# A change to a kernel

A Trainium2 kernel in raw Bass. Each change is traced through the code before it is run; then its result is given, and at the end why.

## The inputs

From the reference program:

~~~python
kernel_name = 'mk_macaron_d2_jaxref_r8_69f16f'
~~~

The reference program's inputs, by name, type and shape:

~~~text
L0_attn_x: float32 [16, 256, 128]
L0_attn_w_qkv: float32 [384, 128]
L0_attn_w_proj: float32 [128, 128]
L0_ffn_W_r: float32 [128, 128]
L0_ffn_W_k: float32 [128, 128]
L0_ffn_W_v: float32 [128, 128]
L0_ffn_mu_r: float32 [128]
L0_ffn_mu_k: float32 [128]
L1_attn_Wq: float32 [128, 128]
L1_attn_bq: float32 [128]
L1_attn_Wk: float32 [128, 128]
L1_attn_Wv: float32 [128, 128]
L1_attn_bv: float32 [128]
L1_attn_Wo: float32 [128, 128]
L1_attn_bo: float32 [128]
L1_attn_lna_w: float32 [128]
L1_attn_lnb_w: float32 [128]
L1_attn_lnc_w: float32 [8]
L1_attn_lnd_w: float32 [8]
L1_attn_lq_w: float32 [8, 8]
L1_attn_lq_b: float32 [8]
L1_attn_lk_w: float32 [8, 8]
L1_attn_lk_b: float32 [8]
L1_attn_lv_w: float32 [8, 8]
L1_attn_lv_b: float32 [8]
L1_attn_threshold: float32 []
L1_attn_temp_base: float32 []
L1_attn_factor: float32 []
L1_ffn_Wr: float32 [128, 8]
L1_ffn_br: float32 [8]
L1_ffn_W1: float32 [8, 128, 256]
L1_ffn_b1: float32 [8, 256]
L1_ffn_W2: float32 [8, 256, 128]
L1_ffn_b2: float32 [8, 128]
~~~

## The kernel

This version passes the check below. Parts that the changes do not touch are left out, as marked.

~~~python
from contextlib import ExitStack
import numpy as np
import concourse.bass as bass
from concourse import mybir
F32 = mybir.dt.float32
BF16 = mybir.dt.bfloat16
I32 = mybir.dt.int32
ALU = mybir.AluOpType
ACT = mybir.ActivationFunctionType
AX = mybir.AxisListType
P = 128
B, T, C = 16, 256, 128
H, HD = 16, 8
NT = T // P
EXP, HID = 8, 256
NF = HID // P
GB = 2
GT = GB * NT
NG = B // GB
HG = 4
VW = 32
MIN_SIZE, MAX_ITER = 64, 3
# ... lines 23 to 30 left out
SC = HD ** -0.25
INV_SQRT = HD ** -0.5
ROWS_QK = 9 * HD
ROW_WIN = ROWS_QK
ROW_MAX = ROWS_QK + 1
ROWS_P1 = ROWS_QK + 1
ROWS_P2 = ROW_MAX + 6
# ... lines 38 to 40 left out
W_Q0, W_K0, W_V0, W_P0, W_R, W_K, W_V, W_Q1, W_O1, W_K1, W_V1 = range(11)
def macaron_kernel(nc, a, out):
    ctx = ExitStack()
    with ctx:
# ... lines 45 to 49 left out
        def sem(name):
            if name not in made:
                made[name] = ctx.enter_context(nc.semaphore(name))
            return made[name]
# ... lines 54 to 63 left out
        w_t = sb("w_t", [P, 11, C])
        w1 = sb("w1", [P, EXP, HID])
        w2 = sb("w2", [P, EXP * NF, C])
        wr = sb("wr", [P, EXP])
        b2 = sb("b2", [EXP, C])
        b1_nat = sb("b1_nat", [EXP * NF, P])
        b1_t = sb("b1_t", [P, EXP * NF])
        cols = sb("cols", [P, 8])
        MU_R, MU_K, LNA, LNB, BV, THR, TMP, FAC = range(8)
        rows = sb("rows", [P, 7, C])
        R_BQ, R_BO, R_LQ, R_LK, R_LV, R_LNC, R_LND = range(7)
        per_head = sb("per_head", [P, 5, HD])
        v_bias = sb("v_bias", [P, C])
        br_row = sb("br_row", [P, EXP])
        head_w = sb("head_w", [P, 3, HD])
        block_w = sb("block_w", [P, 3, C])
        block_mask = sb("block_mask", [P, H, HD])
        bv_rep = sb("bv_rep", [P, P])
        ident = sb("ident", [P, P])
        ident_b = sb("ident_b", [P, P], BF16)
        ones = sb("ones", [P, P])
        ones_b = sb("ones_b", [P, T], BF16)
# ... lines 86 to 89 left out
        pos_row = sb("pos_row", [P, T])
        pos_col = sb("pos_col", [P, NT])
        tri = sb("tri", [P, EXP, EXP])
        st = sb("st", [P, GT, 6])
        mv = sb("mv", [P, GT, 2])
        lnv = sb("lnv", [P, GT])
        rstd = sb("rstd", [P, GT])
# ... lines 97 to 115 left out
        behind = sb("behind", [P, P])
        head_sum = sb("head_sum", [P, H], BF16)
# ... lines 118 to 128 left out
        hvar = sb("hvar", [P, GT * H])
        hln = sb("hln", [P, GT * H])
        hrs = sb("hrs", [P, GT * H])
        q_st = [sb(f"q_st{p}", [P, H, T], BF16) for p in range(2)]
        k_st = [sb(f"k_st{p}", [P, H, T], BF16) for p in range(2)]
# ... lines 134 to 138 left out
        ml_parts = sb("ml_parts", [2 * H, 3, T], BF16)
        e_buf = [sb(f"e_buf{g}", [P, HG, 2 * T]) for g in range(2)]
        w_nat = e_buf[1].rearrange("p a (b c) -> p (a b) c", c=C)
# ... lines 142 to 156 left out
        DIFF, LIM, DONE, KEEP, CW, UP, DN, GUP, GDN, T0, T1, NW, BND = range(13)
        temps = sb("temps", [P, 5, MAX_ITER])
        TEMP, T_POS, T_SAFE, T_LN, Q_SC = range(5)
# ... lines 160 to 176 left out
        gate_t = e_buf[1][0:EXP, NF + 1, :]
        q_chan = y_t[:, 1:1 + T]
        q_nrm = y[:, 0:NT, :].rearrange("p t (d h) -> p t d h", d=HD)
        ps_q = pb("ps_q", [P, 2, 512])
# ... lines 181 to 187 stand in the diff
        scr_k = nc.dram_tensor("scr_k", (B, 3 * PLANE), BF16, kind="Internal").ap()
        scr_m = nc.dram_tensor("scr_m", (2, 3, 2 * H * T), BF16, kind="Internal").ap()
        def key_plane(b, j):
            return scr_k[b].rearrange("(d j n) -> j d n", d=HD, j=3)[j]
        def on_all(src, dims):
            return bass.AP(src.tensor, 0, [[0, P]] + dims)
        def col(j):
# ... lines 195 to 202 stand in the diff
            if isinstance(j, int):
                return (n + by, (j + by) % B) if n + by < LAST else None
# ... lines 205 to 233 left out
        def mix1(f):
            return place(mix_order, 1, f, (2, -5))
        def mix2(b):
            return place(mix_order, 2, b, (2, 6))
        def norm1(f):
            return place(norm_order, 1, f, (3, -6))
        def norm2(f):
            return place(norm_order, 2, f, (3, -1))
# ... lines 242 to 244 left out
        def redo_causal(eng, general):
            eng.wait_ge(sem("setup_vector"), 5)
# ... lines 247 to 260 left out
            with eng.Else():
                general()
# ... lines 263 to 308 stand in the diff
                sp.dma_start(q_st[p][0:ROWS_QK, :, :].rearrange("r h t -> r (h t)"),
                             bass.AP(scr_q.tensor, p * 3 * PLANE, [[H * T, 3 * HD], [0, 3], [1, H * T]]))\
                  .then_inc(landed, 16)
            def key_rows(p, b, landed):
                for i in range(3):
                    sp.dma_start(k_st[p][24 * i:24 * i + 24, :, :].rearrange("r h t -> r (h t)"),
# ... lines 315 to 331 left out
            def max_rows(n, p):
# ... lines 333 to 344 stand in the diff
                    for j in range(3):
                        sp.dma_start(key_plane(g * GB + u, j), parts[:, u, j, :]).then_inc(sem("K_out"), 16)
            def fast_operands(f, b, p, half):
                sp.wait_ge(sem("fast_parts"), f + 1)
                hold()
                sp.dma_start(bass.AP(scr_q.tensor, p * 3 * PLANE, [[T, C], [PLANE, 3], [1, T]]),
# ... lines 351 to 357 left out
            def window_rows(it):
                sp.wait_ge(sem("window_ready"), it)
# ... lines 360 to 366 stand in the diff
                fast_operands(1, 1, 1, B // 2)
                key_parts(NG - 1)
# ... lines 369 to 375 left out
            def general_focus():
                key_parts(NG - 1)
                sp.wait_ge(sem("K_out"), (NG + 1) * 48 * GB)
                base = general_base(sp)
# ... lines 380 to 406 left out
                key_rows(p, f, sem(f"fast_operands_in_{p}"))
            def causal_round(n, p, half):
# ... lines 409 to 423 stand in the diff
                        max_rows(i * 2 + p, p)
            redo_causal(sp, general_causal)
            with sp.Fori(0, NG - 1) as g:
                key_parts(g)
            any_path(sp, fast_focus, general_focus)
            with sp.Fori(0, NG) as g:
# ... lines 430 to 438 stand in the diff
            def const(ins):
                ins.then_inc(sem("consts"), 1)
                done[0] += 1
                pool.wait_ge(sem("consts"), done[0])
            def select(t, op, fill, base, pattern, step):
                const(pool.affine_select(out=t, in_=t, compare_op=op, fill=fill, base=base, pattern=pattern,
                                         channel_multiplier=step))
# ... lines 446 to 455 left out
            for p in range(2):
                const(pool.memset(v_st[p][:, :, :, :], 0.0))
                const(pool.memset(v_st[p][:, :, :, HD:HD + 1], 1.0))
            select(ident_b[:, :], ALU.not_equal, 1.0, 0, [[-1, P]], 1)
            select(mask_q[:, :], ALU.is_ge, MASKED, 0, [[0, 2], [-1, P]], 1)
            select(mask_k[:, :], ALU.is_ge, MASKED, 0, [[0, 2], [1, P]], -1)
# ... lines 462 to 478 stand in the diff
                pool.wait_ge(sem("T_ytc"), l + 1)
                pool.tensor_tensor(dy[:, :], y_t[:, 1:T + 1], y_t[:, 0:T], ALU.subtract).then_inc(sem("F_dy"), 1)
            def mix_square(i):
                pool.wait_ge(sem("F_kr"), i + 1)
                pool.tensor_tensor(ka[:, :], kr[:, :], kr[:, :], ALU.mult).then_inc(sem("F_ka"), 1)
            def mix_gate(i):
                pool.wait_ge(sem("F_ln"), i * 2 + 2)
                pool.tensor_tensor(er[:, :], er[:, :], rec[:, :], ALU.add).then_inc(sem("F_sum"), 1)
            def mix_add(i, b):
                pool.wait_ge(sem("F_gated"), i + 1)
                hold()
                pool.tensor_tensor(x[:, b, :], x[:, b, :], gated[:, :], ALU.add).then_inc(sem("F_x"), 1)
            def ffn(i, l, b):
                mix_step(i, l)
                mix_square(i)
                mix_gate(i)
                mix_add(i, b)
# ... lines 496 to 509 left out
            def causal_parts(f):
                pool.wait_ge(sem("part_hi"), f + 1)
                pool.tensor_tensor(rest[:, :, :], qk32[:, :, :], parts[:, :, 0, :], ALU.subtract)\
                    .then_inc(sem("part_rest"), 1)
                pool.wait_ge(sem("part_rest"), f + 1)
                hold()
                pool.tensor_copy(parts[:, :, 1, :], rest[:, :, :]).then_inc(sem("part_mid"), 1)
            def causal_last_parts(f):
                pool.wait_ge(sem("part_mid"), f + 1)
                pool.tensor_tensor(parts[:, :, 2, :], rest[:, :, :], parts[:, :, 1, :], ALU.subtract)\
                    .then_inc(sem("parts_ready"), 1)
            def causal_values(n, p):
                if not isinstance(n, int) or n >= 2:
                    pool.wait_ge(sem("fast_values"), (n - 1) * NGV + 2)
                pool.wait_ge(sem("G_vc"), n + 1 + 1)
                hold()
                pool.tensor_copy(v_st[p][:, :, :, 0:HD], v_tok[:, :, :, :]).then_inc(sem("fast_v"), 1)
            def causal_keep(n, hp):
# ... lines 528 to 531 left out
                pool.affine_select(out=e, in_=e, compare_op=ALU.is_ge, fill=0.0, base=0,
                                   pattern=[[0, 2], [0, 2], [1, P]], channel_multiplier=-1)\
                    .then_inc(sem("causal_kept"), 1)
            def causal_round(n, p, half):
# ... lines 536 to 556 left out
                if second:
                    mix_square(mix2(n - 2))
                    mix_gate(mix2(n - 2))
                causal_keep(n, 6)
                if after:
                    causal_values(n + 1, 1 - p)
                causal_keep(n, 7)
# ... lines 564 to 579 stand in the diff
            ffn(mix2(B - 1), norm3(B - 1), B - 1)
            def general_causal():
                with pool.Fori(0, B // 2) as i:
                    for p in range(2):
                        n = i * 2 + p
                        ffn(n * 2 + MIXES, n * 3 + NORMS, n)
# ... lines 586 to 667 left out
            def general_focus():
                key_parts(NG - 1)
                base = general_base(pool)
# ... lines 671 to 678 left out
        def _(act):
            act.preload_act_table_set("natural_log_exp_and_others")
            act.wait_ge(sem("consts"), FIRST_CONSTS)
# ... lines 682 to 688 left out
            def token_norm(l, mv, lnv, rstd):
                rsqrt("T", l, NT, mv[:, 0:NT, 1], lnv[:, 0:NT], rstd[:, 0:NT])
            def ffn_tokens(i, l, bank):
                act.wait_ge(sem("T_yt"), l + 1)
                if not isinstance(i, int) or i:
                    act.wait_ge(sem("F_mix"), i * 2)
                copy(y_t[:, 1:T + 1], MIX_BANK[bank][:, 0:T]).then_inc(sem("T_ytc"), 1)
            def ffn_hidden(i, bank):
                act.wait_ge(sem("F_rk"), i + 1)
                if not isinstance(i, int) or i:
                    act.wait_ge(sem("F_gated"), i)
# ... lines 700 to 707 left out
            def ffn_sigmoid(i):
                act.wait_ge(sem("F_sum"), i + 1)
                act.activation(rec[:, :], er[:, :], ACT.Exp, scale=-1.0).then_inc(sem("F_rec"), 1)
            def ffn(i, l):
                token_norm(l, mv, lnv, rstd)
                ffn_tokens(i, l, 0)
                ffn_hidden(i, 0)
                ffn_sigmoid(i)
# ... lines 716 to 762 left out
            def normed_tokens(f):
                act.wait_ge(sem("T_yt"), norm2(f) + 1)
                copy(z_t[:, 0:T], ps_m[:, 0, 0:T]).then_inc(sem("T_ytc"), 1)
# ... lines 766 to 775 left out
            def causal_values(f):
                act.wait_ge(sem("G_v"), f + 1)
                if not isinstance(f, int) or f >= 1:
                    act.wait_ge(sem("fast_v"), f)
                copy(v_tok[:, :, :, :].rearrange("p t h d -> p (t h d)"), ps_m[:, 0, 0:T]).then_inc(sem("G_vc"), 1)
# ... lines 781 to 880 left out
            def key_parts(g):
                act.wait_ge(sem("K_nt"), g + 1)
                act.wait_ge(sem("K_out"), g * 48 * GB + 48 * GB)
                src = ps_m[:, 1, :].rearrange("p (b t) -> p b t", b=GB)
# ... lines 885 to 920 left out
            def pair_exps(n, hp):
# ... lines 922 to 925 left out
                act.activation(e_buf[g % 2][:, hp * 2 % HG:hp * 2 % HG + 2, :], (ps_q, ps_k)[hp % 2][:, :, :],
                               ACT.Exp).then_inc(sem("fast_exp"), 1)
# ... lines 928 to 950 left out
            def general_focus():
# ... lines 952 to 957 left out
                base = general_base(act)
# ... lines 959 to 971 left out
            for k in range(3):
                act.wait_ge(sem("setup_tensor"), k + 1)
                for j in range(4 * k, min(4 * k + 4, 9)):
                    src = SQUARES[k][:, (j % 4) * P:(j % 4 + 1) * P]
                    dst = w_t[:, j, :]
                    if j in (W_Q0, W_K0):
                        src = src.rearrange("p (h d) -> p h d", h=H)
                        dst = dst.rearrange("p (d h) -> p h d", h=H)
                    if j == W_Q1:
                        last = act.activation(dst, src, ACT.Copy, scale=col(LNA))
# ... lines 982 to 1017 stand in the diff
            ffn_tokens(mix2(B - 2), norm3(B - 2), 1)
            ffn_hidden(mix2(B - 2), 1)
            ffn_sigmoid(mix2(B - 2))
            causal_out(B - 1)
            token_norm(norm3(B - 1), mv_k, lnv_k, rstd_k)
# ... lines 1023 to 1043 left out
        def _(pe):
# ... lines 1045 to 1047 left out
            def tokens_t(pre, n, src, dst, tiles):
                pe.wait_ge(named(pre, "_y"), before(pre, "_y") + n * tiles + tiles)
                for t in range(tiles):
                    last = tr(dst[:, t * P:(t + 1) * P], src[:, t, :])
                last.then_inc(named(pre, "_yt"), 1)
            def ffn_hidden(i, bank):
                pe.wait_ge(sem("F_mix"), i * 2 + 2)
                bank = MIX_BANK[bank]
                for t in range(NT):
                    mm(bank[:, T + t * P:T + (t + 1) * P], xr[:, t * P:(t + 1) * P], w_t[:, W_R, :],
                       start=True, stop=True)
                mm(bank[:, 0:T], w_t[:, W_K, :], xk[:, :], start=True, stop=True).then_inc(sem("F_rk"), 1)
            def ffn_out(i, bank):
# ... lines 1061 to 1066 left out
            def ffn(i, l):
                tokens_t("T", l, y, ps_m[:, 0, :], NT)
                ffn_hidden(i, 0)
                ffn_out(i, 0)
            def causal_front(n, l):
# ... lines 1072 to 1074 left out
                mm(ps_m[:, 1, T:2 * T], w_t[:, W_K0, :], z_t[:, 0:T], start=True, stop=True).then_inc(sem("G_qk"), 1)
# ... lines 1076 to 1079 left out
            def queries_keys(f):
                pe.wait_ge(sem("T_ytc"), norm2(f) + 1)
                mm(ps_m[:, 0, 0:T], w_t[:, W_Q0, :], z_t[:, 0:T], start=True, stop=True)
                mm(ps_m[:, 0, T:2 * T], w_t[:, W_K0, :], z_t[:, 0:T], start=True, stop=True).then_inc(sem("G_qk"), 1)
            def values_front(f):
                pe.wait_ge(sem("qk32"), f * 2 + 2)
                for t in range(NT):
                    last = mm(ps_m[:, 0, t * P:(t + 1) * P], z_t[:, t * P:(t + 1) * P], w_t[:, W_V0, :],
                              start=True, stop=True)
                last.then_inc(sem("G_v"), 1)
            def squared_lengths(f):
# ... lines 1091 to 1093 left out
                elif not isinstance(f, int) or f >= 4:
                    pe.wait_ge(sem("F_gated"), mix2(f - 4) + 1)
                elif f == 3:
                    pe.wait_ge(sem("qk_longest"), f)
                mm(ps_o[0:H, 1, :], head_sum[:, :], squares[:, :], start=True, stop=True).then_inc(sem("qk_lengths"), 1)
# ... lines 1099 to 1119 left out
            def causal_values(n, p, g):
# ... lines 1121 to 1165 left out
            def causal_round(n, p, half):
                before, first, second, ahead = within(n, 1, B), within(n, 0, B - 4), within(n, 2, B), within(n, 0, B - 3)
                b = n - 1
                for hp in range(HP):
# ... lines 1170 to 1177 left out
                            pe.wait_ge(sem("G_vc"), n + 2 + 1 if ahead else B)
# ... lines 1179 to 1190 left out
                    elif hp == 3:
                        if second:
                            if within(n, 0, B - 2):
                                pe.wait_ge(sem("qk_longest"), n + 2)
                            else:
                                pe.wait_ge(sem("F_gated"), mix2(n - 3) + 1)
# ... lines 1197 to 1203 left out
                    elif hp == 5:
                        if before:
                            causal_project(b)
                        if ahead:
                            if first:
                                pe.wait_ge(sem("F_gated"), mix1(n + 3) + 1)
                            else:
                                pe.wait_ge(sem("G_vc"), n + 2 + 1)
# ... lines 1212 to 1220 left out
                    elif hp == 7:
                        if ahead:
                            values_front(n + 2)
                        if isinstance(n, int) and n == B - 2:
                            pe.wait_ge(sem("loaded"), n_loads)
# ... lines 1226 to 1266 left out
            def products(n, p, causal):
                q, k, v = q_st[p], k_st[p], v_st[p]
                def value_sums(g):
# ... lines 1270 to 1276 left out
                    for kt in range(NT):
                        for j in range(HG):
# ... lines 1279 to 1284 left out
                                          stop=False, tile_position=(0, VW * j))
                            else:
# ... lines 1287 to 1293 stand in the diff
                    o = ps_k[:, h % 2, :]
                    if causal:
                        mm(o[:, 0:2 * P], ident_b[:, :], mask_k[:, :], start=True, stop=False, skip_group_check=True)
                        mm(o[:, 0:P], k[0:ROWS_P2, h, P:2 * P], q[0:ROWS_P2, h, P:2 * P], start=False, stop=False,
# ... lines 1298 to 1358 left out
            def hidden(m, u, e):
                for f in range(NF):
                    j = e * NF + f
                    pe.wait_ge(sem("M_relu"), m * EXP * NF + j + 1)
# ... lines 1363 to 1365 left out
            def outputs(m, e):
                pe.wait_ge(sem("M_relu"), m * EXP * NF + e * NF + NF + 4)
                pe.wait_ge(sem("M_comb"), m * EXP + e + 1)
# ... lines 1369 to 1503 left out
            def change_sum(it, bank):
                pe.wait_ge(sem("d_total"), it + 1)
                mm(ps_m[:, bank, 0:1], ones[:, :], dtot[:, :], start=True, stop=True).then_inc(sem("d_sum"), 1)
# ... lines 1507 to 1572 left out
            def general_focus():
# ... lines 1574 to 1576 left out
                key_values(NG - 1)
                key_heads(NG - 1)
# ... lines 1579 to 1585 stand in the diff
                            n = base + it * B + b
                            focus_front(it * B + b)
# ... lines 1588 to 1594 left out
                        change_sum(it, 0)
# ... lines 1596 to 1602 stand in the diff
                last.then_inc(sem("setup_tensor"), 1)
            pe.sem_inc(sem("operands_free"), 2)
            pe.sem_inc(sem("values_done"), 2)
            pe.sem_inc(sem("M_out"), 2)
            pe.sem_inc(sem("fast_values"), 2)
# ... lines 1608 to 1639 stand in the diff
            causal_values(B - 1, 1, NGV - 1)
            pe.wait_ge(sem("F_gated"), mix2(B - 3) + 1)
            tokens_t("T", norm3(B - 2), y_b, MIX_BANK[1], NT)
# ... lines 1643 to 1648 left out
            pe.wait_ge(sem("setup_vector"), 4)
            mm(ps_m[:, 0, 0:1], ones[:, :], safe[:, 0:1], start=True, stop=True).then_inc(sem("setup_tensor"), 1)
            pe.wait_ge(sem("F_gated"), mix2(B - 2) + 1)
# ... lines 1652 to 1674 left out
        def _(dve):
            tt, ts, stt, red = dve.tensor_tensor, dve.tensor_scalar, dve.scalar_tensor_tensor, dve.tensor_reduce
            class Steps:
                def __init__(self, name, base, per):
                    self.sem, self.base, self.per, self.k = sem(name), base, per, 0
# ... lines 1680 to 1682 left out
                def wait(self):
                    dve.wait_ge(self.sem, self.base + self.k)
# ... lines 1685 to 1689 left out
            def ln_stats(pre, n, src, tiles, st, mv):
                for t in range(tiles):
                    dve.bn_stats(st[:, t, :], src(t)).then_inc(named(pre, "_st"), 1)
                dve.wait_ge(named(pre, "_st"), before(pre, "_st") + n * tiles + tiles)
                hold()
                for t in range(tiles):
                    dve.bn_aggr(mv[:, t, :], st[:, t, :]).then_inc(named(pre, "_mom"), 1)
# ... lines 1697 to 1708 left out
            def mix_inputs(i):
                dve.wait_ge(sem("F_dy"), i + 1)
                stt(xr[:, :], dy[:, :], col(MU_R), y_t[:, 0:T], ALU.mult, ALU.add).then_inc(sem("F_mix"), 1)
                stt(xk[:, :], dy[:, :], col(MU_K), y_t[:, 0:T], ALU.mult, ALU.add).then_inc(sem("F_mix"), 1)
            def mix_gated(i, bank):
                dve.wait_ge(sem("F_v"), i + 1)
                dve.wait_ge(sem("F_rec"), i + 1)
                dve.wait_ge(sem("F_x"), i + 1)
                stt(gated[:, :], MIX_BANK[bank][:, 0:T], 0.5, rec[:, :], ALU.mult, ALU.mult).then_inc(sem("F_gated"), 1)
            def ffn(i, l, b):
                hold()
                layernorm("T", l, of_x(b), of(y), NT)
                mix_inputs(i)
                mix_gated(i, 0)
                dve.wait_ge(sem("F_x"), i + 1 + 1)
# ... lines 1724 to 1730 left out
            def longest(f):
                dve.wait_ge(sem("qk_lengths"), f + 1)
                hold()
                red(qk_max[:, f, :], ps_o[0:H, 1, :].rearrange("p (s t) -> p s t", s=2), AX.X, ALU.max)\
                    .then_inc(sem("qk_longest"), 1)
# ... lines 1736 to 1782 left out
            def front_norm(f):
                hold()
                ln_stats("T", norm1(f), of_x(f), NT, st, mv)
            def front_normed(f):
                dve.wait_ge(sem("T_yt"), norm2(f - 2) + 1)
                ln_apply("T", norm1(f), of_x(f), of(y), NT, mv, rstd)
            def middle_norm(f):
                dve.wait_ge(sem("F_x"), mix1(f) + 1 + 1)
                hold()
                ln_stats("T", norm2(f), of_x(f), NT, st, mv)
            def middle_normed(f, last):
                dve.wait_ge(sem("T_yt"), last + 1)
                ln_apply("T", norm2(f), of_x(f), of(y), NT, mv, rstd)
# ... lines 1796 to 1801 left out
            def causal_round(n, p, half):
# ... lines 1803 to 1834 left out
                if ahead:
                    middle_normed(n + 2, norm1(n + 3) if first else norm2(n + 1))
                row_maxima(n, 5)
                if before:
                    causal_add(b)
# ... lines 1840 to 1845 stand in the diff
                all_maxima(n)
                if second:
                    mix_gated(mix2(n - 2), 1)
# ... lines 1849 to 1852 left out
            def maxima(n, causal):
# ... lines 1854 to 1862 left out
                if causal:
                    dve.wait_ge(sem("max_done"), n * H + H + 2)
                    ts(ml[:, :, 0, :], nmax[:, :, :], -CLIP, CLIP, ALU.max, ALU.min).then_inc(sem("ml_m"), 1)
# ... lines 1866 to 1875 left out
            def causal_back(n, b):
# ... lines 1877 to 1904 left out
                dve.nop().then_inc(sem("A_o"), 1)
# ... lines 1906 to 2267 left out
            def general_focus():
# ... lines 2269 to 2278 left out
                base = general_base(dve)
# ... lines 2280 to 2297 left out
            def link(ins):
                ins.then_inc(sem("control"), 1)
                step_at[0] += 1
                dve.wait_ge(sem("control"), step_at[0])
            def temperatures():
# ... lines 2303 to 2309 left out
                dve.nop().then_inc(sem("setup_vector"), 1)
                dve.wait_ge(sem("setup_scalar"), 7)
# ... lines 2312 to 2318 left out
                dve.nop().then_inc(sem("path_ready"), 1)
# ... lines 2320 to 2332 left out
            def changes():
                link(red(dtot[:, :], dsum[:, :], AX.X, ALU.add))
                dve.nop().then_inc(sem("d_total"), 1)
            def control(it, bank, fast):
# ... lines 2337 to 2343 left out
                if fast:
                    link(ts(in_win[:, :], pos_col[:, :], c1(CW), None, ALU.is_lt))
                    dve.nop().then_inc(sem("window_ready"), 1)
                else:
                    link(ts(win_row[:, :], pos_row[:, :], c1(CW), MASKED, ALU.is_ge, ALU.mult))
                    dve.nop().then_inc(sem("window_ready"), 1)
                    link(ts(in_win[:, :], pos_col[:, :], c1(CW), None, ALU.is_lt))
                if it:
                    link(ts(c1(LIM), c1(DIFF), col(FAC), col(THR), ALU.mult, ALU.add))
                    link(tt(c1(DONE), c1(DIFF), c1(LIM), ALU.is_lt))
                    link(ts(c1(KEEP), c1(DONE), -1.0, 1.0, ALU.mult, ALU.add))
            dve.sem_inc(sem("max_done"), 2)
            dve.sem_inc(sem("clamp_done"), 2)
            dve.sem_inc(sem("K_hi"), 1)
# ... lines 2358 to 2403 stand in the diff
            dve.sem_inc(sem("fast_o_read"), 1)
            causal_steps(dve, causal_round)
            back_normed(B - 2)
            mix_inputs(mix2(B - 2))
# ... lines 2408 to 2421 left out
            dve.nop().then_inc(sem("setup_vector"), 1)
            causal_add(B - 1)
            back_norm(B - 1)
            dve.wait_ge(sem("setup_tensor"), 8)
            link(ts(c1(T0), ps_m[:, 0, 0:1], float(P) - 0.5, None, ALU.is_lt))
            link(dve.tensor_copy(redo[:, :], c1(T0)))
            dve.nop().then_inc(sem("setup_vector"), 1)
# ... lines 2429 to 2432 left out
            def general_causal():
                dve.wait_ge(sem("loaded"), n_loads + 16)
# ... lines 2435 to 2477 left out
~~~

## The check

Each version is built for the chip and then run in the instruction-level simulator with its race detector on. The run must end, and the outputs must be finite and agree with the reference within bounds. A version can fail by a data race, a semaphore race, a deadlock, NaN or inf, wrong values, a read of memory that it has not written, or a refusal by the build. The simulator fills memory that was never written with NaN and refuses most reads of bytes that still belong to an earlier tile. The race detector takes semaphore waits and drains, with what follows from them, as order. Queue order serves between TensorE's matmuls and transposes, except in the row-tile case below; on another engine it does not order a compute instruction's write after an earlier compute instruction's read, whatever the distance. It also counts as data races, when nothing orders them, two engines on one PSUM bank and 32-partition quadrant, reads included; two matmuls from different row tiles of one tiling mode into one bank and quadrant; and two Pool instructions in which different Q7 cores both read or both write the same 16 partitions, the cores being counted from each operand's start partition. A wait on an engine's compute instruction covers its earlier compute instructions. Most reads of SBUF or PSUM bytes last written under another tensor's name are refused, padding included.

## Change 1, to the kernel above

~~~diff
--- before.py
+++ after.py
@@ -181,7 +181,7 @@
         ps_k = pb("ps_k", [P, 2, 512])
         ps_o = pb("ps_o", [P, 2, 512])
         ps_m = pb("ps_m", [P, 2, 512])
-        MIX_BANK = [ps_m[:, 0, :], ps_o[:, 1, :], ps_k[:, 1, :]]
+        MIX_BANK = [ps_m[:, 0, :], ps_o[:, 1, :], ps_k[:, 1, :], ps_o[:, 0, :]]
         SQUARES = [ps_m[:, 1, :], ps_k[:, 1, :], ps_o[:, 0, :]]
         BACK_BANK = [ps_m[:, 1, :], ps_k[:, 1, :]]
         scr_q = nc.dram_tensor("scr_q", (2, 3, PLANE), BF16, kind="Internal").ap()
@@ -195,8 +195,9 @@
             return cols[:, j:j + 1]
         def c1(j):
             return ctl[:, j:j + 1]
-        SETUP_DMAS, lots = [], []
+        LOTS = {}
         CONSTS = 41
+        MASK_CONSTS = CONSTS - HD
         FIRST_CONSTS = 3
         LAST = MAX_ITER * B
         def follow(n, j, by):
@@ -263,46 +264,48 @@
         block = ctx.enter_context(nc.Block())
         @block.sync
         def _(sp):
-            loads = sem("loaded")
-            def load(dst, src):
-                sp.dma_start(dst, src).then_inc(loads, 16)
-                SETUP_DMAS.append(1)
-            load(w_nat[:, 0:3, :], a["L0_attn_w_qkv"].rearrange("(s o) c -> o s c", s=3))
-            for j, name in ((3, "L0_attn_w_proj"), (4, "L0_ffn_W_r"), (5, "L0_ffn_W_k"), (6, "L0_ffn_W_v"),
+            def load(lot, dst, src):
+                sp.dma_start(dst, src).then_inc(sem(lot), 16)
+                LOTS[lot] = LOTS.get(lot, 0) + 16
+            def load_x(lot, b0, b1):
+                load(lot, x[:, b0:b1, :].rearrange("p b (t c) -> p (b t) c", c=C),
+                     a["L0_attn_x"].rearrange("b (t p) c -> p (b t) c", p=P)[:, b0 * NT:b1 * NT, :])
+            load("weights_in_max_in", w_nat[:, 0:3, :], a["L0_attn_w_qkv"].rearrange("(s o) c -> o s c", s=3))
+            load_x("weights_in_max_in", 0, 1)
+            for j, name in ((4, "L0_ffn_W_r"), (5, "L0_ffn_W_k"), (6, "L0_ffn_W_v"), (3, "L0_attn_w_proj"),
                             (7, "L1_attn_Wq"), (8, "L1_attn_Wo")):
-                load(w_nat[:, j, :], a[name])
-            load(x[:, :, :].rearrange("p b (t c) -> p (b t) c", c=C),
-                 a["L0_attn_x"].rearrange("b (t p) c -> p (b t) c", p=P))
+                load("weights_in_max_in", w_nat[:, j, :], a[name])
             for j, name in ((MU_R, "L0_ffn_mu_r"), (MU_K, "L0_ffn_mu_k"), (LNA, "L1_attn_lna_w")):
-                load(col(j), a[name].rearrange("(p o) -> p o", o=1))
-            lots.append(16 * len(SETUP_DMAS))
-            sp.wait_ge(loads, lots[0])
-            for j, name in ((9, "L1_attn_Wk"), (10, "L1_attn_Wv")):
-                load(w_nat[:, j, :], a[name])
+                load("weights_in_max_in", col(j), a[name].rearrange("(p o) -> p o", o=1))
+            load_x("near_x_in_stored", 1, 4)
             for j, name in enumerate(("L1_attn_lq_w", "L1_attn_lk_w", "L1_attn_lv_w")):
-                load(head_w[:, j, :], bass.AP(a[name].tensor, 0, [[0, H], [HD, HD], [1, HD]]))
-            load(b1_nat[:, :], a["L1_ffn_b1"].rearrange("e (t p) -> (e t) p", p=P))
-            for j, name in ((LNB, "L1_attn_lnb_w"), (BV, "L1_attn_bv")):
-                load(col(j), a[name].rearrange("(p o) -> p o", o=1))
-            for j, name in ((THR, "L1_attn_threshold"), (TMP, "L1_attn_temp_base"), (FAC, "L1_attn_factor")):
-                load(col(j), on_all(a[name], [[1, 1]]))
-            for j, name in ((R_BQ, "L1_attn_bq"), (R_BO, "L1_attn_bo")):
-                load(rows[:, j, :], on_all(a[name], [[1, C]]))
+                load("vectors_in_max_out", head_w[:, j, :], bass.AP(a[name].tensor, 0, [[0, H], [HD, HD], [1, HD]]))
             for j, name in ((R_LQ, "L1_attn_lq_b"), (R_LK, "L1_attn_lk_b"), (R_LV, "L1_attn_lv_b"),
                             (R_LNC, "L1_attn_lnc_w"), (R_LND, "L1_attn_lnd_w")):
-                load(per_head[:, j - R_LQ, :], on_all(a[name], [[1, HD]]))
-            load(br_row[:, :], on_all(a["L1_ffn_br"], [[1, EXP]]))
-            load(wr[:, :], a["L1_ffn_Wr"])
-            load(b2[:, :], a["L1_ffn_b2"])
-            lots.append(16 * len(SETUP_DMAS))
-            sp.wait_ge(loads, lots[1])
-            load(w1[:, :, :], a["L1_ffn_W1"].rearrange("e h f -> h e f"))
-            load(w2[:, :, :], a["L1_ffn_W2"].rearrange("e (t p) h -> p (e t) h", p=P))
-            sp.wait_ge(sem("consts"), CONSTS)
+                load("vectors_in_max_out", per_head[:, j - R_LQ, :], on_all(a[name], [[1, HD]]))
+            for j, name in ((9, "L1_attn_Wk"), (10, "L1_attn_Wv")):
+                load("vectors_in_max_out", w_nat[:, j, :], a[name])
+            load("vectors_in_max_out", b1_nat[:, :], a["L1_ffn_b1"].rearrange("e (t p) -> (e t) p", p=P))
+            for j, name in ((LNB, "L1_attn_lnb_w"), (BV, "L1_attn_bv")):
+                load("vectors_in_max_out", col(j), a[name].rearrange("(p o) -> p o", o=1))
+            for j, name in ((THR, "L1_attn_threshold"), (TMP, "L1_attn_temp_base"), (FAC, "L1_attn_factor")):
+                load("vectors_in_max_out", col(j), on_all(a[name], [[1, 1]]))
+            for j, name in ((R_BQ, "L1_attn_bq"), (R_BO, "L1_attn_bo")):
+                load("vectors_in_max_out", rows[:, j, :], on_all(a[name], [[1, C]]))
+            load("vectors_in_max_out", br_row[:, :], on_all(a["L1_ffn_br"], [[1, EXP]]))
+            load("vectors_in_max_out", wr[:, :], a["L1_ffn_Wr"])
+            load("vectors_in_max_out", b2[:, :], a["L1_ffn_b2"])
+            load_x("far_x_in_window_in", 4, B)
+            sp.wait_ge(sem("consts"), MASK_CONSTS)
             for p in range(2):
-                load(k_st[p][ROW_WIN:ROWS_P2, :, :],
+                load("loaded", k_st[p][ROW_WIN:ROWS_P2, :, :],
                      k_const[ROW_WIN:ROWS_P2, :].unsqueeze(1).broadcast_to([ROWS_P2 - ROW_WIN, H, T]))
-                load(q_st[p][ROW_WIN:ROW_WIN + 1, :, :], ones_b[0:1, :].unsqueeze(1).broadcast_to([1, H, T]))
+                load("loaded", q_st[p][ROW_WIN:ROW_WIN + 1, :, :],
+                     ones_b[0:1, :].unsqueeze(1).broadcast_to([1, H, T]))
+            sp.wait_ge(sem("loaded"), 64)
+            load("loaded", w1[:, :, :], a["L1_ffn_W1"].rearrange("e h f -> h e f"))
+            load("loaded", w2[:, :, :], a["L1_ffn_W2"].rearrange("e (t p) h -> p (e t) h", p=P))
+            assert LOTS["loaded"] == 96
             def hold():
                 sp.sem_inc(sem("held"), 1)
             def query_rows(p, landed):
@@ -333,12 +336,12 @@
                 sp.wait_ge(sem("ml_parts_ready"), n + 1)
                 hold()
                 sp.dma_start(bass.AP(scr_m.tensor, p * 3 * 2 * H * T, [[T, 2 * H], [2 * H * T, 3], [1, T]]),
-                             ml_parts[:, :, :]).then_inc(sem("ml_out"), 16)
-                sp.wait_ge(sem("ml_out"), n * 16 + 16)
+                             ml_parts[:, :, :]).then_inc(sem("vectors_in_max_out"), 16)
+                sp.wait_ge(sem("vectors_in_max_out"), n * 16 + 16 + LOTS["vectors_in_max_out"])
                 hold()
                 sp.dma_start(q_st[p][ROW_MAX:ROWS_P2, :, :].rearrange("r h t -> r (h t)"),
                              bass.AP(scr_m.tensor, p * 3 * 2 * H * T, [[H * T, 6], [1, H * T]]))\
-                  .then_inc(sem("ml_in"), 16)
+                  .then_inc(sem("weights_in_max_in"), 16)
             def key_parts(g):
                 sp.wait_ge(sem("K_parts"), g + 1)
                 for u in range(GB):
@@ -360,7 +363,7 @@
                 for p in range(2):
                     sp.dma_start(k_st[p][ROW_WIN:ROW_WIN + 1, :, :],
                                  win_row[0:1, :].unsqueeze(1).broadcast_to([1, H, T]))\
-                      .then_inc(sem("window_in"), 16)
+                      .then_inc(sem("far_x_in_window_in"), 16)
             def fast_focus():
                 sp.wait_ge(sem("K_out"), NG * 48 * GB)
                 fast_operands(0, 0, 0, B // 2)
@@ -409,15 +412,12 @@
                 if isinstance(n, int) and n in (0, B - 1):
                     return
                 causal_operands(n + 1, 1 - p, half)
-            sp.wait_ge(loads, 16 * len(SETUP_DMAS))
             causal_operands(0, 0, 0)
             causal_operands(1, 1, 0)
             causal_steps(sp, causal_round)
             def general_causal():
                 sp.wait_ge(sem("F_x"), MIXES + 1)
-                load(x[:, :, :].rearrange("p b (t c) -> p (b t) c", c=C),
-                     a["L0_attn_x"].rearrange("b (t p) c -> p (b t) c", p=P))
-                SETUP_DMAS.pop()
+                load_x("loaded", 0, B)
                 with sp.Fori(0, B // 2) as i:
                     for p in range(2):
                         operands(i * 2 + p, p, i * 2 + p, True)
@@ -430,9 +430,9 @@
                 sp.wait_ge(sem("M_x"), NG + g + 1)
                 sp.dma_start(out.rearrange("b (t p) c -> p (b t) c", p=P)[:, bass.ds(g * GT, GT), :],
                              x[:, bass.ds(g * GB, GB), :].rearrange("p b (t c) -> p (b t) c", c=C))\
-                  .then_inc(sem("stored"), 16)
-            sp.wait_ge(sem("stored"), NG * 16)
-        n_loads = 16 * len(SETUP_DMAS)
+                  .then_inc(sem("near_x_in_stored"), 16)
+            sp.wait_ge(sem("near_x_in_stored"), NG * 16 + LOTS["near_x_in_stored"])
+        n_loads = 96
         @block.gpsimd
         def _(pool):
             done = [0]
@@ -462,17 +462,20 @@
             for j in range(3):
                 select(k_const[:, :], ALU.not_equal, 1.0, -(ROW_MAX + 2 * j), [[0, T]], 1)
                 select(sel_l[:, :], ALU.not_equal, 1.0, -(ROW_MAX + 2 * j + 1), [[0, P]], 1)
-            select(behind[:, :], ALU.is_gt, 0.0, 0, [[-1, P]], 1)
-            for d in range(HD):
-                select(head_sum[:, :], ALU.not_equal, 1.0, -d * H, [[-1, H]], 1)
-            select(block_mask[:, :, :], ALU.is_ge, 0.0, 0, [[-HD, H], [0, HD]], 1)
-            select(block_mask[:, :, :], ALU.is_ge, 0.0, HD - 1, [[HD, H], [0, HD]], -1)
-            select(tri[:, :, :], ALU.is_gt, 0.0, 0, [[1, EXP], [-1, EXP]], 0)
-            const(pool.iota(pos_row[:, :], pattern=[[1, T]], base=0, channel_multiplier=0,
-                            allow_small_or_imprecise_dtypes=True))
-            const(pool.iota(pos_col[:, :], pattern=[[P, NT]], base=0, channel_multiplier=1,
-                            allow_small_or_imprecise_dtypes=True))
-            assert done[0] == CONSTS
+            def masks():
+                select(block_mask[:, :, :], ALU.is_ge, 0.0, 0, [[-HD, H], [0, HD]], 1)
+                select(block_mask[:, :, :], ALU.is_ge, 0.0, HD - 1, [[HD, H], [0, HD]], -1)
+                select(behind[:, :], ALU.is_gt, 0.0, 0, [[-1, P]], 1)
+                select(tri[:, :, :], ALU.is_gt, 0.0, 0, [[1, EXP], [-1, EXP]], 0)
+                const(pool.iota(pos_row[:, :], pattern=[[1, T]], base=0, channel_multiplier=0,
+                                allow_small_or_imprecise_dtypes=True))
+                const(pool.iota(pos_col[:, :], pattern=[[P, NT]], base=0, channel_multiplier=1,
+                                allow_small_or_imprecise_dtypes=True))
+                assert done[0] == MASK_CONSTS
+            def head_sums():
+                for d in range(HD):
+                    select(head_sum[:, :], ALU.not_equal, 1.0, -d * H, [[-1, H]], 1)
+                assert done[0] == CONSTS
             def hold():
                 pool.sem_inc(sem("held"), 1)
             def mix_step(i, l):
@@ -564,16 +567,24 @@
                 if second:
                     mix_add(mix2(n - 2), n - 2)
             pool.sem_inc(sem("F_x"), 1)
-            ffn(mix1(0), norm1(0), 0)
-            for f in range(2):
-                mix_step(mix1(f + 1), norm1(f + 1))
-                if f:
-                    causal_last_parts(0)
-                    causal_values(0, 0)
-                mix_square(mix1(f + 1))
-                mix_gate(mix1(f + 1))
-                mix_add(mix1(f + 1), f + 1)
-                causal_parts(f)
+            mix_step(mix1(0), norm1(0))
+            masks()
+            mix_square(mix1(0))
+            mix_gate(mix1(0))
+            mix_step(mix1(1), norm1(1))
+            mix_add(mix1(0), 0)
+            head_sums()
+            mix_square(mix1(1))
+            mix_gate(mix1(1))
+            causal_parts(0)
+            mix_step(mix1(2), norm1(2))
+            causal_last_parts(0)
+            mix_add(mix1(1), 1)
+            causal_values(0, 0)
+            mix_square(mix1(2))
+            mix_gate(mix1(2))
+            mix_add(mix1(2), 2)
+            causal_parts(1)
             causal_last_parts(1)
             causal_steps(pool, causal_round)
             ffn(mix2(B - 2), norm3(B - 2), B - 2)
@@ -982,36 +993,43 @@
                     else:
                         last = copy(dst, src)
                 last.then_inc(sem("setup_scalar"), 1)
+                if k == 0:
+                    token_norm(norm1(0), mv, lnv, rstd)
             act.sem_inc(sem("exp_done"), 2)
             act.sem_inc(sem("M_relu"), 4)
             act.sem_inc(sem("fast_exp"), 2)
             act.sem_inc(sem("fast_evac"), 2)
             act.sem_inc(sem("G_vc"), 1)
-            token_norm(norm1(0), mv, lnv, rstd)
             ffn_tokens(mix1(0), norm1(0), 2)
             token_norm(norm1(1), mv, lnv, rstd)
             ffn_hidden(mix1(0), 2)
+            ffn_tokens(mix1(1), norm1(1), 3)
             ffn_sigmoid(mix1(0))
+            token_norm(norm2(0), mv, lnv, rstd)
+            normed_tokens(0)
+            token_norm(norm1(2), mv, lnv, rstd)
+            ffn_hidden(mix1(1), 3)
+            causal_parts(0)
+            ffn_sigmoid(mix1(1))
+            ffn_tokens(mix1(2), norm1(2), 2)
+            causal_values(0)
+            token_norm(norm2(1), mv, lnv, rstd)
+            ffn_hidden(mix1(2), 2)
+            normed_tokens(1)
+            ffn_sigmoid(mix1(2))
+            token_norm(norm1(3), mv, lnv, rstd)
+            causal_parts(1)
+            causal_values(1)
             act.wait_ge(sem("setup_tensor"), 4)
             copy(b1_t[:, :], ps_m[:, 1, 256:256 + EXP * NF]).then_inc(sem("setup_scalar"), 1)
-            for f in range(2):
-                ffn_tokens(mix1(f + 1), norm1(f + 1), 2)
-                token_norm(norm2(f), mv, lnv, rstd)
-                ffn_hidden(mix1(f + 1), 2)
-                normed_tokens(f)
-                token_norm(norm1(f + 2), mv, lnv, rstd)
-                ffn_sigmoid(mix1(f + 1))
-                causal_parts(f)
-                causal_values(f)
-                if f == 0:
-                    act.wait_ge(sem("setup_tensor"), 6)
-                    act.activation(w_t[:, W_K1, :], ps_q[:, 0, 0:P], ACT.Copy, scale=col(LNB))
-                    act.activation(w_t[:, W_V1, :], ps_q[:, 0, P:2 * P], ACT.Copy, scale=col(LNB))\
-                        .then_inc(sem("setup_scalar"), 1)
-                    act.wait_ge(sem("setup_vector"), 3)
-                    act.activation(temps[:, T_LN, :], temps[:, T_SAFE, :], ACT.Ln).then_inc(sem("setup_scalar"), 1)
-                    act.wait_ge(sem("setup_scalar"), 6)
-                    act.activation(temps[:, Q_SC, :], temps[:, T_LN, :], ACT.Exp, scale=-0.5).then_inc(sem("setup_scalar"), 1)
+            act.wait_ge(sem("setup_tensor"), 6)
+            act.activation(w_t[:, W_K1, :], ps_q[:, 0, 0:P], ACT.Copy, scale=col(LNB))
+            act.activation(w_t[:, W_V1, :], ps_q[:, 0, P:2 * P], ACT.Copy, scale=col(LNB))\
+                .then_inc(sem("setup_scalar"), 1)
+            act.wait_ge(sem("setup_vector"), 3)
+            act.activation(temps[:, T_LN, :], temps[:, T_SAFE, :], ACT.Ln).then_inc(sem("setup_scalar"), 1)
+            act.wait_ge(sem("setup_scalar"), 6)
+            act.activation(temps[:, Q_SC, :], temps[:, T_LN, :], ACT.Exp, scale=-0.5).then_inc(sem("setup_scalar"), 1)
             causal_steps(act, causal_round)
             max_exps(B - 1)
             evacuate_group(B - 1, NGV - 1)
@@ -1287,7 +1305,7 @@
                                 last = mm(o[rows_j, :], v[:, kt, HG * g + j, :], e[:, j, kt * T:(kt + 1) * T],
                                           start=kt == 0, stop=kt == NT - 1, tile_position=(0, VW * j))
                     last.then_inc(sem("values_done"), 1)
-                pe.wait_ge(sem("ml_in"), n * 16 + 16)
+                pe.wait_ge(sem("weights_in_max_in"), n * 16 + 16 + LOTS["weights_in_max_in"])
                 pe.wait_ge(sem("values_ready"), n + 1)
                 for h in range(H):
                     pe.wait_ge(sem("exp_done"), n * H + h + 1)
@@ -1579,7 +1597,7 @@
                 base = general_base(pe)
                 for it in range(MAX_ITER):
                     if it:
-                        pe.wait_ge(sem("window_in"), 32 * it)
+                        pe.wait_ge(sem("far_x_in_window_in"), LOTS["far_x_in_window_in"] + 32 * it)
                     with pe.Fori(0, B // 2) as i:
                         for p in range(2):
                             b = i * 2 + p
@@ -1596,7 +1614,7 @@
                 mix_tokens(NG)
                 mix_logits(NG, 0)
             pe.wait_ge(sem("consts"), FIRST_CONSTS)
-            pe.wait_ge(sem("loaded"), lots[0])
+            pe.wait_ge(sem("weights_in_max_in"), LOTS["weights_in_max_in"])
             for k in range(3):
                 for j in range(4 * k, min(4 * k + 4, 9)):
                     last = tr(SQUARES[k][:, (j % 4) * P:(j % 4 + 1) * P], w_nat[:, j, :])
@@ -1608,32 +1626,36 @@
             pe.wait_ge(sem("setup_scalar"), 3)
             tokens_t("T", norm1(0), y, MIX_BANK[2], NT)
             ffn_hidden(mix1(0), 2)
+            tokens_t("T", norm1(1), y, MIX_BANK[3], NT)
             ffn_out(mix1(0), 2)
+            ffn_hidden(mix1(1), 3)
+            tokens_t("T", norm2(0), y, ps_m[:, 0, :], NT)
+            queries_keys(0)
+            pe.wait_ge(sem("F_gated"), mix1(0) + 1)
+            tokens_t("T", norm1(2), y, MIX_BANK[2], NT)
+            values_front(0)
+            ffn_out(mix1(1), 3)
             pe.wait_ge(sem("consts"), CONSTS)
-            pe.wait_ge(sem("loaded"), lots[1])
+            squared_lengths(0)
+            ffn_hidden(mix1(2), 2)
+            pe.wait_ge(sem("vectors_in_max_out"), LOTS["vectors_in_max_out"])
             tr(ps_m[:, 1, 256:256 + EXP * NF], b1_nat[:, :], EXP * NF).then_inc(sem("setup_tensor"), 1)
             pe.wait_ge(sem("setup_vector"), 1)
             for j in range(3):
                 last = tr(ps_k[:, 0, j * P:(j + 1) * P], e_buf[0][:, j, 0:P])
             last.then_inc(sem("setup_tensor"), 1)
-            for f in range(2):
-                pe.wait_ge(sem("F_gated"), mix1(f) + 1)
-                tokens_t("T", norm1(f + 1), y, MIX_BANK[2], NT)
-                ffn_hidden(mix1(f + 1), 2)
-                if f:
-                    pe.wait_ge(sem("G_vc"), f + 1)
-                tokens_t("T", norm2(f), y, ps_m[:, 0, :], NT)
-                queries_keys(f)
-                ffn_out(mix1(f + 1), 2)
-                values_front(f)
-                squared_lengths(f)
-                if f == 0:
-                    pe.wait_ge(sem("setup_vector"), 2)
-                    mm(ps_q[:, 0, 0:P], w_nat[:, 9, :], block_w[:, 1, :], start=True, stop=True)
-                    mm(ps_q[:, 0, P:2 * P], w_nat[:, 10, :], block_w[:, 2, :], start=True, stop=True)\
-                        .then_inc(sem("setup_tensor"), 1)
-                    mm(ps_q[:, 1, 0:P], bv_rep[:, :], block_w[:, 2, :], start=True, stop=True)\
-                        .then_inc(sem("setup_tensor"), 1)
+            pe.wait_ge(sem("G_vc"), 2)
+            tokens_t("T", norm2(1), y, ps_m[:, 0, :], NT)
+            ffn_out(mix1(2), 2)
+            queries_keys(1)
+            values_front(1)
+            squared_lengths(1)
+            pe.wait_ge(sem("setup_vector"), 2)
+            mm(ps_q[:, 0, 0:P], w_nat[:, 9, :], block_w[:, 1, :], start=True, stop=True)
+            mm(ps_q[:, 0, P:2 * P], w_nat[:, 10, :], block_w[:, 2, :], start=True, stop=True)\
+                .then_inc(sem("setup_tensor"), 1)
+            mm(ps_q[:, 1, 0:P], bv_rep[:, :], block_w[:, 2, :], start=True, stop=True)\
+                .then_inc(sem("setup_tensor"), 1)
             pe.wait_ge(sem("setup_scalar"), 5)
             pe.wait_ge(sem("F_gated"), mix1(2) + 1)
             causal_steps(pe, causal_round)
@@ -1840,6 +1862,8 @@
                 row_maxima(n, 6)
                 if isinstance(n, int) and n == B - 1:
                     mix_gates(0, 0)
+                if isinstance(n, int) and n == 0:
+                    dve.wait_ge(sem("far_x_in_window_in"), LOTS["far_x_in_window_in"])
                 if within(n, 0, B - 5):
                     front_norm(n + 4)
                 row_maxima(n, 7)
@@ -2358,46 +2382,53 @@
             dve.sem_inc(sem("M_comb"), 2)
             dve.sem_inc(sem("o_evac"), 2)
             dve.wait_ge(sem("consts"), FIRST_CONSTS)
-            dve.wait_ge(sem("loaded"), lots[0])
+            dve.wait_ge(sem("weights_in_max_in"), LOTS["weights_in_max_in"])
             front_norm(0)
             ln_apply("T", norm1(0), of_x(0), of(y), NT, mv, rstd)
             mix_inputs(mix1(0))
+            dve.wait_ge(sem("near_x_in_stored"), LOTS["near_x_in_stored"])
             front_norm(1)
             dve.wait_ge(sem("T_yt"), norm1(0) + 1)
             ln_apply("T", norm1(1), of_x(1), of(y), NT, mv, rstd)
             mix_gated(mix1(0), 2)
-            dve.wait_ge(sem("consts"), CONSTS)
-            dve.wait_ge(sem("loaded"), lots[1])
-            link(dve.tensor_copy(rows[:, R_LQ:R_LND + 1, :].rearrange("p j (h d) -> p j h d", h=H),
-                                 per_head[:, :, :].unsqueeze(2).broadcast_to([P, 5, H, HD])))
+            dve.wait_ge(sem("F_rk"), mix1(0) + 1)
+            mix_inputs(mix1(1))
+            middle_norm(0)
+            middle_normed(0, norm1(1))
+            front_norm(2)
+            front_normed(2)
+            dve.wait_ge(sem("consts"), MASK_CONSTS)
+            dve.wait_ge(sem("vectors_in_max_out"), LOTS["vectors_in_max_out"])
             for j in range(3):
                 link(tt(e_buf[0][:, j, 0:P].rearrange("p (h d) -> p h d", h=H), block_mask[:, :, :],
                         head_w[:, j, :].unsqueeze(1).broadcast_to([P, H, HD]), ALU.mult))
             dve.nop().then_inc(sem("setup_vector"), 1)
-            for f in range(2):
-                mix_inputs(mix1(f + 1))
-                middle_norm(f)
-                middle_normed(f, norm1(f + 1))
-                if f == 0:
-                    dve.wait_ge(sem("setup_tensor"), 5)
-                    for j in range(3):
-                        link(ts(block_w[:, j, :], ps_k[:, 0, j * P:(j + 1) * P], SC if j == 1 else 1.0, None, ALU.mult))
-                    for row in (block_w[:, 0, :], block_w[:, 1, :], rows[:, R_LQ, :], rows[:, R_LK, :]):
-                        per = row.rearrange("p (h d) -> p h d", h=H)
-                        link(red(hvar[:, 0:H], per, AX.X, ALU.add))
-                        link(stt(per, hvar[:, 0:H].unsqueeze(2).broadcast_to([P, H, HD]), -1.0 / HD, per, ALU.mult, ALU.add))
-                    link(ts(rows[:, R_BQ, :], rows[:, R_BQ, :], SC, None, ALU.mult))
-                    link(ts(bv_rep[:, :], ones[:, :], col(BV), None, ALU.mult))
-                    dve.nop().then_inc(sem("setup_vector"), 1)
-                front_norm(f + 2)
-                front_normed(f + 2)
-                mix_gated(mix1(f + 1), 2)
-                longest(f)
-                if f == 0:
-                    dve.wait_ge(sem("setup_tensor"), 7)
-                    link(tt(v_bias[:, :], ps_q[:, 1, 0:P], rows[:, R_LV, :], ALU.add))
-                    link(dve.memset(c1(CW), float(max(min(T, 256), MIN_SIZE))))
-                    temperatures()
+            mix_gated(mix1(1), 3)
+            dve.wait_ge(sem("F_rk"), mix1(1) + 1)
+            mix_inputs(mix1(2))
+            middle_norm(1)
+            middle_normed(1, norm1(2))
+            longest(0)
+            link(dve.tensor_copy(rows[:, R_LQ:R_LND + 1, :].rearrange("p j (h d) -> p j h d", h=H),
+                                 per_head[:, :, :].unsqueeze(2).broadcast_to([P, 5, H, HD])))
+            dve.wait_ge(sem("setup_tensor"), 5)
+            for j in range(3):
+                link(ts(block_w[:, j, :], ps_k[:, 0, j * P:(j + 1) * P], SC if j == 1 else 1.0, None, ALU.mult))
+            mix_gated(mix1(2), 2)
+            front_norm(3)
+            front_normed(3)
+            for row in (block_w[:, 0, :], block_w[:, 1, :], rows[:, R_LQ, :], rows[:, R_LK, :]):
+                per = row.rearrange("p (h d) -> p h d", h=H)
+                link(red(hvar[:, 0:H], per, AX.X, ALU.add))
+                link(stt(per, hvar[:, 0:H].unsqueeze(2).broadcast_to([P, H, HD]), -1.0 / HD, per, ALU.mult, ALU.add))
+            link(ts(rows[:, R_BQ, :], rows[:, R_BQ, :], SC, None, ALU.mult))
+            link(ts(bv_rep[:, :], ones[:, :], col(BV), None, ALU.mult))
+            dve.nop().then_inc(sem("setup_vector"), 1)
+            longest(1)
+            dve.wait_ge(sem("setup_tensor"), 7)
+            link(tt(v_bias[:, :], ps_q[:, 1, 0:P], rows[:, R_LV, :], ALU.add))
+            link(dve.memset(c1(CW), float(max(min(T, 256), MIN_SIZE))))
+            temperatures()
             link(ts(low_behind[:, :], pos_col[:, :], -LOW, LOW * (T - 1), ALU.mult, ALU.add))
             dve.sem_inc(sem("row_max"), 1)
             dve.sem_inc(sem("fast_o_t"), 2)
~~~

### Trace

1. The hunks, in order.
- `MIX_BANK[3] = ps_o[:, 0, :]`, the same bank as `SQUARES[2]`.
- `LOTS` replaces `SETUP_DMAS`/`lots`; `MASK_CONSTS = 33`.
- SP loads are split over `weights_in_max_in`, `near_x_in_stored`, `vectors_in_max_out`, `far_x_in_window_in` and `loaded`, four of which also carry the old `ml_in`, `stored`, `ml_out` and `window_in`.
- `max_rows`, `window_rows`, the stores and `general_causal` use the new names; `n_loads = 96`.
- Pool: masks and head sums move into the prologue, which is reordered.
- ACT, PE and DVE prologues are interleaved for images 0 to 2. Image 1 uses bank 3.
- DVE waits for far x in round 0. The setup arithmetic moves later.

2. Load counts. Weights lot: 1 qkv + 1 x + 6 matrices + 3 columns = 11, or 176. Vectors: 3+5+2+1+2+3+2+1+1+1 = 21, or 336. Near x 16, far x 16. `loaded`: 4 row loads = 64, then w1 and w2 = 96, which meets the assert. Waits on an entire lot total satisfy the Trainium skill's DMA page: only the full increment says that the data has landed.

3. Can a shared semaphore's later user meet an earlier wait? `max_rows` issues its DMAs after `ml_parts_ready`, far behind the waits for 176 and 336 on PE and DVE. Its own wait for n=0 is 352, for n=1 it is 368. PE waits 192 for n=0. Stores follow `M_x`, so the wait for 16 has passed; the last wait is NG*16+16 = 144. Window rows follow `window_ready`, after DVE's wait for 16. PE waits 48 for it=1. The `loaded` wait for 64 comes before w1 and w2 are issued, so only the four row loads can meet it. The redo load of x raises `loaded` to 112, which DVE awaits as `n_loads + 16`.

4. x coverage. Image 0 is in the first lot. Images 1 to 3 are behind `near_x_in_stored` before `front_norm(1)`. `front_norm(4)` in round 0 is directly after the far wait. Pool writes x[b] only after `F_gated`, which follows DVE's reads. Closed.

5. Constants. The old total was 41 with 14 after `sel_l`, so 27 come before. Masks add 6 (33), head sums add 8 (41). SP waits 33 for `k_const` and `ones_b`. DVE waits 33 before `block_mask`. PE waits 41 before `squared_lengths(0)` reads `head_sum`. Pool reaches `masks()` after `T_ytc` 1, whose chain needs only `FIRST_CONSTS` and the first lot. There is no cycle.

6. Norm order. DVE makes norm1(0), norm1(1), norm2(0), norm1(2), norm2(1), norm1(3), as before; PE transposes the first five in that order, giving `T_yt` 1 to 5, and ACT copies give `T_ytc` 1 to 5. Overwrites of `y` wait `T_yt` 1, 2, 3, 4, 5. Each matches.

7. Is image 1 safe beside image 0? PE writes bank 3 after `setup_scalar` 3, so ACT has read `SQUARES[2]`. ACT writes `y_t` for image 1 after `F_mix` 2. DVE overwrites `xr` and `xk` only after `wait_ge(sem("F_rk"), mix1(0) + 1)`, and for image 2 after `F_rk` 2. `ffn_hidden(mix1(1), 3)` on ACT waits `F_gated` 1, which covers `kr`, `rec` and PE's read of `ka`. `gated` waits `F_x` 2, then 3. Bank 2 is reused after `F_gated` 1.

8. First trip for a cycle. ACT `sigmoid(0)` stands after `ffn_tokens(1)`, which needs `T_yt` 2. PE gives that before `ffn_out(0)`, DVE having applied norm1(1) before `mix_gated(0)`. Pool's `mix_step(1)` before `mix_add(0)` needs `T_ytc` 2, already given by ACT. The middle trip: `values_front(0)` needs `qk32` 2 from ACT `causal_parts(0)`, behind `ffn_hidden(1)`, whose `F_rk` 2 PE has already issued. Pool's `mix_step(2)` gets `T_ytc` 4 after `sigmoid(1)`, and its `F_sum` 2 comes earlier in Pool order. No cycle.

9. Last trip. PE `ffn_hidden(2)` needs `F_mix` 6; DVE gives it before `setup_tensor` 5 is awaited. PE gives 5 after `setup_vector` 1, already issued by DVE. ACT `token_norm(norm1(3))` needs DVE past `mix_gated(2)`, which needs `ffn_out(2)` and `sigmoid(2)`, both earlier in their streams. PE `values_front(1)` then needs `qk32` 4 from ACT. `fast_v` 1 for ACT `causal_values(1)` comes from Pool after `G_vc` 2. This runs through.

10. ps_o bank 1: DVE reads it in `longest(0)`, now after `middle_normed(1)`. Can `squared_lengths(1)` overwrite it? PE passes `values_front(1)`, waiting `qk32` 4; ACT issues `causal_parts(1)` after `token_norm(norm1(3))`, which waits for the statistics of DVE's `front_norm(3)`, behind `longest(0)`. Ordered.

11. ps_m: `z_t` and bank 0 are reused after `G_vc` 2 and `T_yt` 5. Bank 1 holds the b1 transpose until ACT copies it (`setup_scalar` 4); PE waits for 5 before the rounds. `setup_tensor` keeps 1-3, 4, 5, 6, 7; `setup_vector` keeps 1, 2, 3; `setup_scalar` keeps 4 to 7. `w_nat` slots 9 and 10 are read before `setup_tensor` 6, ahead of any exp into `e_buf[1]`.

12. ps_q bank 1: PE writes `ps_q[:, 1, 0:P]`, and DVE reads it for `v_bias` after `longest(1)`. PE's printed waits before the rounds are `setup_scalar` 5 and `F_gated` 3; neither covers that read. Formerly DVE's later work on norm2(1) put PE behind it. Now it rests on PE's first waits in round 0. The credit `dve.sem_inc(sem("row_max"), 1)` follows `v_bias` and `temperatures()`, and would order PE if PE waits for it first. The deciding lines (1099-1119, 1170-1177) are left out, so this stays open.

13. Weighing. Counts, credits, buffers and cycles close; step 10 shows a moved read whose order holds through another engine. The riskiest new access is the `v_bias` read of ps_q bank 1. No printed line closes it, though the credit issued after it is the likely one. No certain fault stands, so the forecast is a narrow pass, with a PSUM data race there as the main alternative.

Verdict before the run: it passes the check (chance of passing: 60 in 100).

### Result

The version passed the check. It also gave the right result on a Trainium2 chip.

## Why change 1 passed

A near version deadlocked:

~~~text
DeadlockException: Deadlock detected!
simulate(): machine quiescent with 18 timeline(s) still parked — deadlock:
  Core 0: DVE waits for ACT, ACT waits for DVE.
  The program has branches, so an instruction said to be still to come may never run.
  Core 0: DVE is stuck at I-14100 (EventSemaphore, just before kernel.py:1739): F_rec (Sem165) is 2 and must be >= 3. ACT I-2783 (Activation, kernel.py:721) would add 1, but comes 2 instructions after I-2779, where ACT is stuck; 17 more instructions would add to it.
[cut]
~~~

From that version to this one (the hunks that bear on the fault; 11 others are left out):

~~~diff
--- before.py
+++ after.py
@@ -1017,6 +1017,6 @@
             ffn_hidden(mix1(2), 2)
             normed_tokens(1)
+            ffn_sigmoid(mix1(2))
             token_norm(norm1(3), mv, lnv, rstd)
-            ffn_sigmoid(mix1(2))
             causal_parts(1)
             causal_values(1)
~~~

It could most easily have broken in the interleaved prologue, where ACT and DVE each wait on the other around image 2 and `norm1(3)`. DVE runs `mix_gated(mix1(2), 2)` before `front_norm(3)`, and `mix_gated` waits for `F_rec` at 3. ACT's `token_norm(norm1(3), mv, lnv, rstd)` needs the moments that `front_norm(3)` makes.

The line that keeps this right is `ffn_sigmoid(mix1(2))`, placed before that `token_norm`. It waits for `F_sum` at 3, which Pool gives after ACT's own earlier `ffn_hidden(mix1(2), 2)`, so the third `F_rec` does not depend on `front_norm(3)`.

In the near version the two ACT calls are swapped. The message shows DVE with `F_rec (Sem165) is 2 and must be >= 3`. The adder, ACT I-2783, stands 2 instructions after I-2779, where ACT is stuck. That is likely the wait of `token_norm(norm1(3))`, since the message does not name ACT's semaphore. The 11 other differing hunks are not printed; they are described only as not bearing on the fault.

The deciding rule comes from the code and the message: each engine takes its stream in order, so an increment behind a blocked wait never arrives. The Trainium skill calls ACT and DVE queues strict FIFO.

The trace in hindsight. The forecast was right. Step 9 decided it: `token_norm(norm1(3))` needs DVE past `mix_gated(2)`, which needs `sigmoid(2)`, "both earlier in their streams". That is the very order the near version reverses. Recounted: 11 loads give 176, 21 give 336, constants run 27, 33, 41, and the last store wait is 144.

Step 12 left the `v_bias` read of ps_q bank 1 open, resting on left-out lines and a likely `row_max` credit. The pass settles that the race detector found no race there; which line orders it is still not printed. The chip run gave the right result.

To carry over. When prologue work for several images is interleaved by hand, check for each engine that every increment another engine awaits is issued before any wait that needs that other engine's later work, including two adjacent calls such as a sigmoid and a norm.
